# A change to a kernel

A Trainium2 kernel in raw Bass. Each change is traced through the code before it is run; then its result is given, and at the end why.

## The inputs

From the reference program:

~~~python
kernel_name = 'mk_gnn_preln_d2_gnn_r8_5cfd81'
~~~

The reference program's inputs, by name, type and shape:

~~~text
x: float32 [6250, 128]
src: int32 [206250]
dst: int32 [206250]
edge_attr_128: float32 [206250, 128]
edge_weight: float32 [206250]
L0_gnn_kernel: float32 [128, 128]
L0_gnn_bias: float32 [128]
L1_gnn_W_fwd: float32 [256, 128]
L1_gnn_b_fwd: float32 [128]
L1_gnn_W_back: float32 [256, 128]
L1_gnn_b_back: float32 [128]
L1_gnn_gamma: float32 [128]
L1_gnn_beta: float32 [128]
~~~

## The kernel

This version passes the check below. Parts that the changes do not touch are left out, as marked.

~~~python
from contextlib import ExitStack
import numpy as np
import concourse.bass as bass
from concourse import mybir
F32 = mybir.dt.float32
BF16 = mybir.dt.bfloat16
I16 = mybir.dt.int16
I32 = mybir.dt.int32
ALU = mybir.AluOpType
ACT = mybir.ActivationFunctionType
AX_X = mybir.AxisListType.X
N = 6250
E = 206250
F = 128
P = 128
NP, NT = 125, 50
J = 8
GE = P * J
NG = 2 * -(-E // (2 * GE))
EP = NG * GE
FULL = E // GE
EC = EP // P
ROWFULL, ROWTAIL = divmod(E, EC)
TAILP, TAILJ = divmod(E - FULL * GE, J)
PADKEY = N
SPARE = N + 1
ROWS = 6400
REC = 4
K = 4
LN_EPS = 1e-5
AGG_EPS = 1e-7
SLOPE = 0.01
WJ = 2 * J
SLOTS = 64
STEP = 4
NEAR = 16 * -(-(E // STEP + 1) // 16)
TILES = ROWS // P
HI = -(-N // P)
SUPER = TILES // 2
PAIRS = P
HH = 2 * HI
ROUND = 12582912.0
NODE_CUTS = (slice(0, 120), slice(120, NP))
EDGE_CUTS = (slice(0, 112), slice(112, ROWFULL))
def semaphores(nc, ctx, prefix):
    taken = []
    def sem(name):
        taken.append(nc.alloc_semaphore(prefix + name))
        return taken[-1]
    def clear():
        nc.clear_and_free_semaphores(taken)
        nc.all_engine_barrier()
    ctx.callback(clear)
    return sem
class Net:
    pass
def setup_and_degrees(nc, d):
    with ExitStack() as ctx:
        sb = lambda name, shape, dt=F32: ctx.enter_context(nc.sbuf_tensor(name, shape, dt))
        sem = semaphores(nc, ctx, "setup_")
        CUT = 10
# ... lines 62 to 67 left out
        rec = sb("rec", [P, NG, REC, J])
# ... lines 69 to 106 left out
        step = sem("step")
        stored = sem("stored")
        cleared = sem("cleared")
        AT, THEN = 20, 36
        SECTIONS = ((1, AT, "offsets"), (AT, THEN, "deviations"), (THEN, NG // 4, None))
        block = ctx.enter_context(nc.Block())
        @block.sync
        def _(sp):
# ... lines 115 to 139 left out
            sp.dma_start(groups(d.dst_offset), rel16[:]).then_inc(stored, 16)
            sp.dma_start(d.rec.rearrange("g p r -> p g r"), rec[:].rearrange("p g r j -> p g (r j)")).then_inc(stored, 16)
            sp.wait_ge(g_ready, 1)
            for cut in NODE_CUTS:
# ... lines 144 to 147 left out
        def _(pool):
            nc.gpsimd.memset(d.ident[:], 0.0).then_inc(ident_ready, 1)
            nc.gpsimd.memset(d.ones[:], 1.0).then_inc(iota_ready, 1)
            nc.gpsimd.iota(iota_i[:], pattern=[[1, P]], base=0, channel_multiplier=0).then_inc(iota_ready, 1)
            nc.gpsimd.iota(d.part_i[:], pattern=[[0, J]], base=0, channel_multiplier=1).then_inc(iota_ready, 1)
            pool.wait_ge(ident_ready, 1)
            nc.gpsimd.affine_select(out=d.ident[:], in_=d.ident[:], compare_op=ALU.not_equal, fill=1.0, base=0,
# ... lines 155 to 161 left out
        def _(act):
            act.wait_ge(x_in, 32)
            for t in range(NT):
                if t >= 2:
                    act.wait_ge(sums_ready, t - 1)
                nc.scalar.activation(scratch[:, t % 2, :], x[:, t, :], ACT.Copy, accum_out=stat[:, 0, t:t + 1]).then_inc(sums_ready, 1)
            act.wait_ge(mean_ready, 1)
            for t in range(NT):
                act.wait_ge(sums_ready, NT + t - 1)
                nc.scalar.activation(scratch[:, t % 2, :], x[:, t, :], ACT.Square, bias=stat[:, 0, t:t + 1], accum_out=stat[:, 1, t:t + 1]).then_inc(sums_ready, 1)
            act.wait_ge(var_ready, 1)
            nc.scalar.activation(stat[:, 2, :], stat[:, 1, :], ACT.Sqrt).then_inc(std_ready, 1)
# ... lines 174 to 179 left out
        def _(dve):
            count = [0]
            def link(ins):
                count[0] += 1
                ins.then_inc(done, 1)
                dve.wait_ge(done, count[0])
# ... lines 186 to 213 left out
            nc.vector.tensor_copy(w_parts[:, 2, :, :], twice(row_f[:]))
            nc.vector.tensor_copy(numbers[:], d.iota[:]).then_inc(parts_ready, 1)
            dve.wait_ge(parts_ready, 1)
            def offsets():
                dve.wait_ge(base_ready, 1)
                link(nc.vector.tensor_copy(base_b[:], spread[:, 0:NG]))
                nc.vector.tensor_copy(d.base_i[:], base_b[0:1, :])
                nc.vector.tensor_tensor(rel_f, dst_f, base_b[:].unsqueeze(2).to_broadcast([P, NG, J]), ALU.subtract).then_inc(rec_ready, 1)
                dve.wait_ge(rec_ready, 1)
                nc.vector.tensor_copy(rel16[:], rel_f).then_inc(rec_ready, 1)
# ... lines 224 to 228 left out
                dve.wait_ge(sums_ready, NT)
                nc.vector.tensor_scalar(stat[:, 0, :], stat[:, 0, :], -1.0 / F, None, ALU.mult).then_inc(mean_ready, 1)
            def deviations():
                dve.wait_ge(wide_summed, 1)
                nc.vector.tensor_scalar(d.windowed[:], spread[0:1, 256:257], 0.5, None, ALU.is_lt)
                dve.wait_ge(sums_ready, 2 * NT)
                nc.vector.tensor_scalar(stat[:, 1, :], stat[:, 1, :], 1.0 / F, LN_EPS, ALU.mult, ALU.add).then_inc(var_ready, 1)
                dve.wait_ge(std_ready, 1)
                link(nc.vector.reciprocal(stat[:, 1, :], stat[:, 2, :]))
                nc.vector.tensor_tensor(stat[:, 0, :], stat[:, 0, :], stat[:, 1, :], ALU.mult).then_inc(scale_ready, 1)
            def one_hots(i, h):
                n = 2 * i + h
                pair = lambda t, width: t[:, bass.ds(WJ * n, WJ), :].unsqueeze(2).to_broadcast([P, WJ, width // 2, 2])
                counted = lambda width: numbers[:, 0:width].rearrange("p (c two) -> p c two", two=2).unsqueeze(1).to_broadcast([P, WJ, width // 2, 2])
                for m, cols in enumerate((col_w[:, h, :, 3, :], col_hot[:, h, :, :])):
                    nc.vector.tensor_tensor(in_twos(cols), counted(NT), pair(col_of[:, m, :, :], NT), ALU.is_equal).then_inc(step, 1)
                    nc.vector.tensor_tensor(in_twos(row_hot[:, h, m, :, :]), counted(P), pair(row_of[:, m, :, :], P), ALU.is_equal)
                dve.wait_ge(step, 2 * n + 1)
                for part in range(3):
                    last = nc.vector.tensor_tensor(in_twos(col_w[:, h, :, part, :]), in_twos(col_w[:, h, :, 3, :]), pair(w_parts[:, part, :, :], NT), ALU.mult)
                last.then_inc(hot_ready, 1)
# ... lines 250 to 268 left out
            link(nc.vector.tensor_scalar(has_edge[:], deg[:], 0.0, None, ALU.is_gt))
            nc.vector.tensor_scalar(deg[:], deg[:], 1e-30, None, ALU.max).then_inc(var_ready, 1)
            dve.wait_ge(std_ready, 2)
            link(nc.vector.reciprocal(stat[:, 0, :], stat[:, 2, :]))
            link(nc.vector.tensor_tensor(d.dinv[:], stat[:, 0, :], has_edge[:], ALU.mult))
            dve.wait_ge(normed, NT)
            nc.vector.tensor_tensor(x[:], x[:], d.dinv[:].unsqueeze(2).to_broadcast([NP, NT, F]), ALU.mult).then_inc(g_ready, 1)
        @block.tensor
        def _(pe):
            def offsets():
                pe.wait_ge(rec_in, 16 * 3)
                pe.wait_ge(iota_ready, 3)
                nc.tensor.matmul(spread[:, 0:NG], d.ones[0:1, :], dst_f[0:1, :, 0], start=True, stop=True).then_inc(base_ready, 1)
                pe.wait_ge(wide_ready, 1)
                nc.tensor.matmul(spread[0:1, 256:257], wide[:, 2:3], d.ones[:, 0:1], start=True, stop=True).then_inc(wide_summed, 1)
            def chunks(i, h, first, last):
                pe.wait_ge(hot_ready, 2 * i + h + 1)
                for j in range(WJ):
                    ends = dict(start=first and j == 0, stop=last and j == WJ - 1)
                    nc.tensor.matmul(hist[:, 0:4 * NT], row_hot[:, h, 0, j, :], col_w[:, h, j, :, :].rearrange("p s n -> p (s n)"), **ends)
                    done_with = nc.tensor.matmul(hist_dst[:, 0:NT], row_hot[:, h, 1, j, :], col_hot[:, h, j, :], **ends)
                done_with.then_inc(hist_ready if last else hot_used, 1)
            chunks(0, 0, True, False)
            chunks(0, 1, False, False)
            for begin, end, then in SECTIONS:
                with pe.Fori(begin, end) as i:
                    chunks(i, 0, False, False)
                    chunks(i, 1, False, False)
                if then == "offsets":
                    offsets()
            chunks(NG // 4, 0, False, True)
def edge_pass(nc, d, name, rows_from, row_at, key_row, tables, weighted=False, attr=False, window_sums=False):
    width = tables[0].shape[1]
    windowed = row_at is None
    key_lin = (d.src_key, d.dst_key)[key_row]
    with ExitStack() as ctx:
        sb = lambda nm, shape, dt=F32: ctx.enter_context(nc.sbuf_tensor(f"{name}_{nm}", shape, dt))
        sem = semaphores(nc, ctx, name + "_")
        rec = sb("rec", [P, 2, REC, J])
        key_b = sb("key_b", [P, 2, P, J], I16)
        same = sb("same", [P, 2, J, P])
        earlier = sb("earlier", [P, J, P])
        before = sb("before", [P, J])
        to_f = sb("to_f", [P, J])
        to_i = sb("to_i", [P, 2, J], I32)
        pay = sb("pay", [P, 2, J, F])
        sums = sb("sums", [P, 2, J, width])
        if not windowed:
            at_i = sb("at_i", [P, 2, J], I32)
            rows = sb("rows", [P, 2, J, F])
        if attr:
            attrs = sb("attrs", [P, 2, J, F])
        if windowed:
            rel_b = sb("rel_b", [P, 2, P, J], BF16)
            window = sb("window", [P, 2, F])
            spread_hot = sb("spread_hot", [P, 2, J, P])
            sum_hot = sb("sum_hot", [P, 2, J, P])
        B = 4
        PAIR = J // 2
        bank, row_bank, win_bank = d.bank[0:B], d.bank[4:6], d.bank[6:8]
        rec_in = [sem(f"rec_in{h}") for h in range(2)]
        key_in = [sem(f"key_in{h}") for h in range(2)]
        at_in = [sem(f"at_in{h}") for h in range(2)]
        attr_in = [sem(f"attr_in{h}") for h in range(2)]
        tail_in = sem("tail_in")
        rel_in = [sem(f"rel_in{h}") for h in range(2)]
        window_in = [sem(f"window_in{h}") for h in range(2)]
        rows_in = [[sem(f"rows_in{h}_{j}") for j in range(J)] for h in range(2)] if not windowed else None
        spread_ready, same_ready, sum_ready = sem("spread_ready"), sem("same_ready"), sem("sum_ready")
        step, to_ready = sem("step"), sem("to_ready")
        row_ready = sem("row_ready")
        paid = sem("paid")
        summed = sem("summed")
        group_done = sem("group_done")
        window_added = sem("window_added")
        staged = sem("staged")
        turns, load_turns = sem("turns"), sem("load_turns")
        added = [sem(f"added{k}") for k in range(K)]
        per_table = J // K
        LAST = NG // 2 - 1
        block = ctx.enter_context(nc.Block())
        def loop(eng, half):
            half(0, 0, True)
            half(0, 1, True)
            with eng.Fori(1, LAST) as i:
                half(i, 0, False)
                half(i, 1, False)
            half(LAST, 0, False)
            half(LAST, 1, False)
        def group_at(g):
            return slice(g * GE, (g + 1) * GE) if isinstance(g, int) else bass.ds(g * GE, GE)
        @block.sync
        def _(sp):
            def half(i, h, first):
                g = 2 * i + h
                if not first:
                    sp.wait_ge(to_ready, g - 1)
                    sp.sem_inc(load_turns, 1)
                    sp.wait_ge(paid, J * (g - 1))
                    sp.sem_inc(load_turns, 1)
                everywhere = lambda a: a[group_at(g)].rearrange("(o e) -> o e", o=1).to_broadcast([P, GE])
                flat = lambda t: t[:, h, :, :].rearrange("p q j -> p (q j)")
                sp.dma_start(rec[:, h, :, :].rearrange("p r j -> p (r j)"),
                             d.rec[bass.ds(g, 1), :, :].rearrange("o p r -> (o p) r")).then_inc(rec_in[h], 16)
                if windowed:
                    sp.dma_start(flat(rel_b), everywhere(d.dst_offset)).then_inc(rel_in[h], 16)
                sp.dma_start(flat(key_b), everywhere(key_lin)).then_inc(key_in[h], 16)
                if not first:
                    sp.wait_ge(group_done, g - 1)
                    sp.sem_inc(load_turns, 1)
                if windowed:
                    base = sp.value_load(d.base_i[0:1, bass.ds(g, 1)], min_val=0, max_val=N)
                    sp.dma_start(window[:, h, :], rows_from[bass.ds(base, P), :]).then_inc(window_in[h], 16)
                if not windowed:
                    sp.dma_start(at_i[:, h, :], row_at[group_at(g)].rearrange("(p j) -> p j", j=J)).then_inc(at_in[h], 16)
                if attr and not (isinstance(g, int) and g == FULL):
                    sp.dma_start(flat(attrs), d.edge_attr[group_at(g), :].rearrange("(p j) f -> p (j f)", j=J)).then_inc(attr_in[h], 16)
                if attr and isinstance(g, int) and g == FULL:
                    at = g * GE + TAILP * J
                    sp.dma_start(flat(attrs[0:TAILP]), d.edge_attr[g * GE:at, :].rearrange("(p j) f -> p (j f)", j=J)).then_inc(attr_in[h], 16)
                    sp.dma_start(attrs[TAILP:TAILP + 1, h, 0:TAILJ, :].rearrange("p j f -> p (j f)"),
                                 d.edge_attr[at:E, :].rearrange("(p j) f -> p (j f)", p=1)).then_inc(tail_in, 16)
            loop(sp, half)
        @block.gpsimd
        def _(pool):
# ... lines 394 to 402 left out
                    pool.sem_inc(turns, 1)
                nc.gpsimd.indirect_dma_start(
                    out=rows[:, h, j, :], out_offset=None, in_=rows_from,
                    in_offset=bass.IndirectOffsetOnAxis(ap=at_i[:, h, j:j + 1], axis=0)).then_inc(rows_in[h][j], 16)
            def scatter(i, h, j, first):
                g = 2 * i + h
                if j == 0:
                    pool.wait_ge(to_ready, g + 1)
                if j % 2 == 0:
                    pool.wait_ge(staged, PAIR * g + j // 2 + 1)
                    for k in (j % K, j % K + 1):
                        if not (first and h == 0 and j < K):
                            pool.wait_ge(added[k], 16 * (per_table * g + j // K))
                    pool.sem_inc(turns, 1)
                nc.gpsimd.indirect_dma_start(
                    out=tables[j % K], out_offset=bass.IndirectOffsetOnAxis(ap=to_i[:, h, j:j + 1], axis=0),
                    in_=sums[:, h, j, :], in_offset=None, compute_op=ALU.add).then_inc(added[j % K], 16)
            for j in range(J):
                gather(0, 0, j, True)
            for j in range(J):
                gather(0, 1, j, True)
                scatter(0, 0, j, True)
            with pool.Fori(1, NG // 2) as i:
                for j in range(J):
                    gather(i, 0, j, False)
                    scatter(i - 1, 1, j, False)
                for j in range(J):
                    gather(i, 1, j, False)
                    scatter(i, 0, j, False)
            for j in range(J):
                scatter(LAST, 1, j, False)
            for k in range(K):
                pool.wait_ge(added[k], 16 * per_table * NG)
        @block.vector
        def _(dve):
            def add_window(g, h):
                dve.wait_ge(group_done, g + 1)
                base = dve.value_load(d.base_i[0:1, bass.ds(g, 1)], min_val=0, max_val=N)
                if not isinstance(g, int) or g > 0:
                    dve.wait_ge(window_added, g)
                at = bass.ds(base, P)
                nc.vector.tensor_tensor(d.attr_sums[:, at], d.attr_sums[:, at], win_bank[h][:, 0:P], ALU.add).then_inc(window_added, 1)
            def half(i, h, first):
                g = 2 * i + h
                dve.wait_ge(rec_in[h], 16 * (i + 1))
                if not first:
                    dve.wait_ge(group_done, g - 1)
                per_edge = lambda r: rec[:, h, r, :].unsqueeze(2).to_broadcast([P, J, P])
                by_chunk = lambda t: t[:, h, :, :].rearrange("p q j -> p j q")
                if windowed:
                    dve.wait_ge(rel_in[h], 16 * (i + 1))
                    nc.vector.tensor_tensor(spread_hot[:, h, :, :], by_chunk(rel_b), d.part[:, 0:1].unsqueeze(2).to_broadcast([P, J, P]), ALU.is_equal).then_inc(spread_ready, 1)
                dve.wait_ge(key_in[h], 16 * (i + 1))
                nc.vector.tensor_tensor(same[:, h, :, :], by_chunk(key_b), per_edge(key_row), ALU.is_equal).then_inc(same_ready, 1)
                if windowed:
                    nc.vector.tensor_tensor(sum_hot[:, h, :, :], d.iota[:].unsqueeze(1).to_broadcast([P, J, P]), per_edge(2),
                                            ALU.is_equal).then_inc(sum_ready, 1)
                dve.wait_ge(same_ready, g + 1)
                nc.vector.tensor_tensor(earlier[:], same[:, h, :, :], d.before_me[:].unsqueeze(1).to_broadcast([P, J, P]), ALU.mult).then_inc(step, 1)
                nc.vector.tensor_tensor(to_f[:], d.spare[:], rec[:, h, key_row, :], ALU.subtract)
                dve.wait_ge(step, 4 * g + 1)
                nc.vector.reduce_sum(before[:], earlier[:], AX_X).then_inc(step, 1)
                dve.wait_ge(step, 4 * g + 2)
                nc.vector.scalar_tensor_tensor(to_f[:], before[:], 0.0, to_f[:], ALU.is_gt, ALU.mult).then_inc(step, 1)
                dve.wait_ge(step, 4 * g + 3)
                nc.vector.tensor_tensor(to_f[:], to_f[:], rec[:, h, key_row, :], ALU.add).then_inc(step, 1)
                dve.wait_ge(step, 4 * g + 4)
                if not first:
                    for k in range(K):
                        dve.wait_ge(added[k], 16 * per_table * (g - 1))
                nc.vector.tensor_copy(to_i[:, h, :], to_f[:]).then_inc(to_ready, 1)
                dve.wait_ge(to_ready, g + 1)
                if windowed and not (first and h == 0):
                    add_window(g - 1, 1 - h)
            loop(dve, half)
            if windowed:
                add_window(NG - 1, 1)
        @block.tensor
        def _(pe):
            def half(i, h, first):
                g = 2 * i + h
                def spread(j):
                    if not windowed or j >= J:
                        return
                    if not (first and h == 0 and j < 2):
                        pe.wait_ge(paid, J * g + j - 1)
                    nc.tensor.matmul(row_bank[j % 2][:, 0:F], spread_hot[:, h, j, :], window[:, h, :], start=True, stop=True).then_inc(row_ready, 1)
                if windowed:
                    pe.wait_ge(spread_ready, g + 1)
                    pe.wait_ge(window_in[h], 16 * (i + 1))
                spread(0)
                spread(1)
                pe.wait_ge(same_ready, g + 1)
                if windowed:
                    pe.wait_ge(sum_ready, g + 1)
                    if not first:
                        pe.wait_ge(window_added, g - 1)
                if attr:
                    pe.wait_ge(attr_in[h], 16 * (i + 1))
                    if isinstance(i, int) and g == FULL:
                        pe.wait_ge(tail_in, 16)
                for j in range(J):
                    ends = dict(start=(j == 0), stop=(j == J - 1))
                    if window_sums:
                        nc.tensor.matmul(win_bank[h][:, 0:P], attrs[:, h, j, :], sum_hot[:, h, j, :], **ends)
                    pe.wait_ge(paid, J * g + j + 1)
                    if j % 2 == 0 and not (first and h == 0):
                        pe.wait_ge(staged, PAIR * (g - 1) + j // 2 + 1)
                    at = j % 2 * width
                    last = nc.tensor.matmul(bank[j // 2][:, at:at + F], same[:, h, j, :], pay[:, h, j, :], start=True, stop=True)
                    if attr:
                        last = nc.tensor.matmul(bank[j // 2][:, at + F:at + 2 * F], same[:, h, j, :], attrs[:, h, j, :], start=True, stop=True)
                    last.then_inc(summed, 1)
                    spread(j + 2)
                pe.wait_ge(summed, J * (g + 1))
                pe.sem_inc(group_done, 1)
            loop(pe, half)
        @block.scalar
        def _(act):
            def half(i, h, first):
                g = 2 * i + h
                def make_pay(j):
                    if j >= J:
                        return
                    if j == 0:
                        act.wait_ge(rec_in[h], 16 * (i + 1))
                        if not first:
                            act.wait_ge(group_done, g - 1)
                    if windowed:
                        act.wait_ge(row_ready, J * g + j + 1)
                        row = row_bank[j % 2][:, 0:F]
                    else:
                        act.wait_ge(rows_in[h][j], 16 * (i + 1))
                        row = rows[:, h, j, :]
                    if weighted:
                        nc.scalar.activation(pay[:, h, j, :], row, ACT.Copy, scale=rec[:, h, 3, j:j + 1]).then_inc(paid, 1)
                    else:
                        nc.scalar.copy(pay[:, h, j, :], row).then_inc(paid, 1)
                make_pay(0)
                for j in range(J):
                    make_pay(j + 1)
                    if j % 2 == 0:
                        continue
                    act.wait_ge(summed, J * g + j + 1)
                    if not first:
                        for k in (j % K - 1, j % K):
                            act.wait_ge(added[k], 16 * (per_table * (g - 2) + j // K + 1))
                    nc.scalar.copy(sums[:, h, j - 1:j + 1, :].rearrange("p j f -> p (j f)"), bank[j // 2][:, 0:2 * width]).then_inc(staged, 1)
            loop(act, half)
def gcn_nodes(nc, d):
    with ExitStack() as ctx:
        sb = lambda name, shape, dt=F32: ctx.enter_context(nc.sbuf_tensor("n1_" + name, shape, dt))
        sem = semaphores(nc, ctx, "n1_")
        HT = NT // 2
        PB = 3
        acc = sb("acc", [NP, NT, F])
        part = sb("part", [NP, PB, HT, F])
        x = sb("x", [NP, NT, F])
        scaled = sb("scaled", [NP, 2, F])
        accT = sb("accT", [F, 2, NP])
        squares = sb("squares", [NP, 2, F])
        w = sb("w", [F, F])
        bias = sb("bias", [NP, F])
        stat = sb("stat", [NP, 3, NT])
        EC = E // NP
        one = sb("one", [NP, EC])
        next_one = sb("next_one", [NP, EC])
        cnt_tp = sb("cnt_tp", [TILES, P])
        cnt_pt = sb("cnt_pt", [P, TILES])
        tile_cnt = sb("tile_cnt", [TILES, 1])
        tile_cnt_b = sb("tile_cnt_b", [TILES, P])
        after_me = sb("after_me", [P, P])
        start = sb("start", [P, TILES])
        near_row = sb("near_row", [P, TILES])
        near_row_i = sb("near_row_i", [P, TILES], I32)
        first_at = sb("first_at", [P, TILES])
        end_at = sb("end_at", [P, TILES])
        bad = sb("bad", [P, 2])
        near = sb("near", [P, TILES, SLOTS])
        hi = sb("hi", [P, TILES, SLOTS])
        outside = sb("outside", [P, TILES, SLOTS])
        place_bank, prod, small = d.bank[0:4], d.bank[5:7], d.bank[7]
        turned = (d.bank[4], d.bank[7])
        turned_at = lambda t: turned[t % 2][:, 0:NP]
        cnt_turn, start_bank, bad_sum = small[:, 0:TILES], small[:, P:P + TILES], small[0:1, 2 * P:2 * P + 1]
        batches = [(t, min(t + 4, SUPER)) for t in range(0, SUPER, 4)]
        acc_in = [sem(f"acc_in{r}") for r in range(2)]
        part_in = [sem(f"part_in{b}") for b in range(PB)]
        x_in, w_in, part_used, done = sem("x_in"), sem("w_in"), sem("part_used"), sem("done")
        turn_ready, accT_ready, prod_ready, prod_used = sem("turn_ready"), sem("accT_ready"), sem("prod_ready"), sem("prod_used")
# ... lines 593 to 603 left out
        def _(sp):
            def load_part(n):
                r, k = divmod(n, K)
                if n >= PB:
                    sp.wait_ge(part_used, n - PB + 1)
                for cut in NODE_CUTS:
                    sp.dma_start(part[cut, n % PB, :, :], half(nodes(d.tab_gcn[k]), r)[cut, :, 0:F]).then_inc(part_in[n % PB], 16)
            sp.dma_start(d.count_dst.rearrange("(p t) -> p t", p=NP), d.cnt_dst[:]).then_inc(cnt_stored, 16)
            for at, t in ((0, one), (1, next_one)):
                for cut in NODE_CUTS:
                    sp.dma_start(t[cut, :], d.dst_f[at:at + E].rearrange("(p c) -> p c", p=NP)[cut, :]).then_inc(dst_in, 16)
            for cut in NODE_CUTS:
                sp.dma_start(half(acc, 0)[cut], half(nodes(d.g), 0)[cut]).then_inc(acc_in[0], 16)
# ... lines 617 to 625 left out
            sp.dma_start(w[:], d.kernel).then_inc(w_in, 16)
            sp.dma_start(bias[:], d.bias.rearrange("(o f) -> o f", o=1).to_broadcast([NP, F])).then_inc(w_in, 16)
            for cut in NODE_CUTS:
                sp.dma_start(x[cut], nodes(d.x)[cut]).then_inc(x_in, 16)
# ... lines 630 to 643 left out
        def _(pool):
            pool.wait_ge(row_ready, 1)
            pool.sem_inc(turns, 1)
            for t in range(TILES):
                nc.gpsimd.indirect_dma_start(
                    out=near[:, t, :], out_offset=None, in_=d.near,
                    in_offset=bass.IndirectOffsetOnAxis(ap=near_row_i[:, t:t + 1], axis=0)).then_inc(near_in, 16)
        @block.vector
        def _(dve):
            count = [0]
            def link(ins):
                count[0] += 1
                ins.then_inc(done, 1)
                dve.wait_ge(done, count[0])
            def starts():
# ... lines 659 to 666 left out
                link(nc.vector.reduce_sum(tile_cnt[:], cnt_tp[:], AX_X))
                nc.vector.tensor_copy(tile_cnt_b[:], tile_cnt[:].to_broadcast([TILES, P])).then_inc(cnt_ready, 1)
                dve.wait_ge(cnt_turned, 1)
                nc.vector.tensor_copy(cnt_pt[:], cnt_turn).then_inc(cnt_copied, 1)
# ... lines 671 to 700 left out
            def add_up(r):
                dve.wait_ge(acc_in[r], 32)
                for n in range(r * K, (r + 1) * K):
                    dve.wait_ge(part_in[n % PB], 32 * (n // PB + 1))
                    nc.vector.tensor_tensor(half(acc, r), half(acc, r), part[:, n % PB, :, :], ALU.add).then_inc(part_used, 1)
                    dve.wait_ge(part_used, n + 1)
            def products(r):
                for t in range(r * HT, (r + 1) * HT):
                    dve.wait_ge(prod_ready, t + 1)
                    nc.vector.scalar_tensor_tensor(scaled[:, t % 2, :], prod[t % 2][0:NP, 0:F], d.dinv[:, t:t + 1], bias[:],
                                                   ALU.mult, ALU.add).then_inc(prod_used, 1)
                    dve.wait_ge(prod_used, t + 1)
                    nc.vector.scalar_tensor_tensor(x[:, t, :], scaled[:, t % 2, :], 0.0, x[:, t, :], ALU.max, ALU.add,
                                                   accum_out=stat[:, 0, t:t + 1]).then_inc(x1_ready, 1)
                dve.wait_ge(x1_ready, HT * (r + 1))
                here = slice(r * HT, (r + 1) * HT)
                nc.vector.tensor_scalar(stat[:, 0, here], stat[:, 0, here], -1.0 / F, None, ALU.mult).then_inc(mean_ready, 1)
            starts()
            add_up(0)
# ... lines 720 to 725 left out
            dve.wait_ge(squared, NT)
            nc.vector.tensor_scalar(stat[:, 1, :], stat[:, 1, :], 1.0 / F, LN_EPS, ALU.mult, ALU.add).then_inc(var_ready, 1)
            dve.wait_ge(std_ready, 1)
            link(nc.vector.reciprocal(stat[:, 1, :], stat[:, 2, :]))
            dve.wait_ge(mean_ready, 2)
            nc.vector.tensor_tensor(stat[:, 0, :], stat[:, 0, :], stat[:, 1, :], ALU.mult).then_inc(scale_ready, 1)
        @block.tensor
        def _(pe):
# ... lines 734 to 736 left out
            nc.tensor.matmul(start_bank, after_me[:], cnt_pt[:], start=True, stop=False)
            nc.tensor.matmul(start_bank, tile_cnt_b[:], after_me[0:TILES, 0:TILES], start=False, stop=True).then_inc(start_ready, 1)
            pe.wait_ge(bad_ready, 1)
            nc.tensor.matmul(bad_sum, bad[:, 0:1], d.ones[:, 0:1], start=True, stop=True).then_inc(bad_summed, 1)
            def turn(t):
                if t >= 2:
                    pe.wait_ge(accT_ready, t - 1)
                nc.tensor.transpose(turned_at(t), acc[:, t, :], d.ident[0:NP, 0:NP]).then_inc(turn_ready, 1)
            def tiles(r):
                pe.wait_ge(part_used, K * (r + 1))
                turn(r * HT)
                for t in range(r * HT, (r + 1) * HT):
                    if t + 1 < (r + 1) * HT:
                        turn(t + 1)
                    if t >= 2:
                        pe.wait_ge(prod_used, t - 1)
                    pe.wait_ge(accT_ready, t + 1)
                    nc.tensor.matmul(prod[t % 2][0:NP, 0:F], accT[:, t % 2, :], w[:], start=True, stop=True).then_inc(prod_ready, 1)
            pe.wait_ge(w_in, 32)
            tiles(0)
# ... lines 757 to 767 left out
        def _(act):
            def turns_of(r):
                for t in range(r * HT, (r + 1) * HT):
                    act.wait_ge(turn_ready, t + 1)
                    if t >= 2:
                        act.wait_ge(prod_ready, t - 1)
                    nc.scalar.copy(accT[:, t % 2, :], turned_at(t)).then_inc(accT_ready, 1)
            def square(r):
                act.wait_ge(mean_ready, r + 1)
                for t in range(r * HT, (r + 1) * HT):
                    if t >= 2:
                        act.wait_ge(squared, t - 1)
                    nc.scalar.activation(squares[:, t % 2, :], x[:, t, :], ACT.Square, bias=stat[:, 0, t:t + 1],
                                         accum_out=stat[:, 1, t:t + 1]).then_inc(squared, 1)
            turns_of(0)
            for n, (t0, t1) in enumerate(batches):
                for m, kept in enumerate((d.lo, d.hi)):
                    act.wait_ge(places_turned, 2 * n + m + 1)
                    nc.scalar.copy(kept[:, t0:t1, :].rearrange("p t q -> p (t q)"), place_bank[2 * m + n % 2][:, 0:(t1 - t0) * P]).then_inc(places_copied, 1)
            square(0)
            turns_of(1)
# ... lines 789 to 794 left out
def dense_sums(nc, d):
    with ExitStack() as ctx:
        sb = lambda nm, shape, dt=F32: ctx.enter_context(nc.sbuf_tensor("ds_" + nm, shape, dt))
        sem = semaphores(nc, ctx, "ds_")
        QN = WJ
        GOES = PAIRS // QN
        PB = 4
        BATCHES = PAIRS // PB
        PER_GO = QN // PB
        HB = 4
        BLOCKS = -(-HI // HB)
        CHUNK = 10
        CHUNKS = TILES // CHUNK
        POOL_CHUNKS = 2
# ... lines 809 to 820 left out
        B = len(pair_bank)
# ... lines 822 to 835 left out
        FIRST_GO = {1: 2, 2: 3, 4: 4, 5: 5, 6: 6, 8: 7}
        AHEAD_GO = {10: 0, 11: 1}
        wide = lambda b: min(HB, HI - b * HB)
        def cut_chunk(eng, ops, c, link):
            tiles = slice(c * CHUNK, (c + 1) * CHUNK)
            h1 = src_sums[:, c * CHUNK * F:(c + 1) * CHUNK * F].rearrange("p (t f) -> p t f", f=F)
            eng.wait_ge(h1_in[c], 16)
            link(ops.tensor_copy(parts[:, tiles, 0, :], h1))
            link(ops.tensor_tensor(h1, h1, parts[:, tiles, 0, :], ALU.subtract))
            link(ops.tensor_copy(parts[:, tiles, 1, :], h1))
            ops.tensor_tensor(parts[:, tiles, 2, :], h1, parts[:, tiles, 1, :], ALU.subtract).then_inc(parts_ready[c], 1)
            eng.wait_ge(parts_ready[c], 1)
            ops.memset(src_sums[:, c * CHUNK * F:(c + 1) * CHUNK * F], 0.0).then_inc(src_zeroed, 1)
        def loop(eng, pair_of_tiles, head=1, peeled=0):
            for i in range(head):
                pair_of_tiles(i, 0, i == 0, False)
                pair_of_tiles(i, 1, i == 0, False)
            last = SUPER // 2 - peeled
            with eng.Fori(head, last) as i:
                pair_of_tiles(i, 0, False, False)
                pair_of_tiles(i, 1, False, False)
            for i in range(last, SUPER // 2):
                pair_of_tiles(i, 0, False, False)
                pair_of_tiles(i, 1, False, False)
            pair_of_tiles(SUPER // 2, 0, False, True)
# ... lines 861 to 889 left out
            def link(ins):
                count[0] += 1
                ins.then_inc(cut, 1)
                pool.wait_ge(cut, count[0])
# ... lines 894 to 913 left out
        def _(dve):
            count = [0]
            def link(ins):
                count[0] += 1
                ins.then_inc(done, 1)
                dve.wait_ge(done, count[0])
            def one_hots(t, odd, go, first=False):
# ... lines 921 to 930 left out
                nc.vector.tensor_tensor(in_twos(lo_hot[:, go % 2, :, :]), counted(P), per_place(0, P), ALU.is_equal)
                nc.vector.tensor_tensor(in_twos(hi_hot[:, go % 2, :, :]), counted(HH), per_place(1, HH), ALU.is_equal).then_inc(hot_ready, 1)
            nc.vector.tensor_copy(ident_b[:], d.ident[:]).then_inc(ready, 1)
            link(nc.vector.tensor_copy(numbers[:], d.iota[:]))
# ... lines 935 to 958 left out
            def pairs(t, h, batch, first=False):
                go, at = divmod(batch, PER_GO)
                if at == 0:
                    pe.wait_ge(hot_ready, GOES * t + go + 1)
                if not (first and batch < B):
                    back = B if batch >= B else batch + BATCHES - max(n for n in range(BATCHES) if n % B == batch)
                    pe.wait_ge(pair_copied, BATCHES * t + batch - back + 1)
                for c in range(PB):
                    q = at * PB + c
                    last = nc.tensor.matmul(pair_bank[batch % B][:, c * HH:(c + 1) * HH], lo_hot[:, go % 2, q, :], hi_hot[:, go % 2, q, :],
                                            start=True, stop=True)
                last.then_inc(pair_ready, 1)
# ... lines 971 to 976 left out
                def turn(b):
                    if b >= BLOCKS:
                        return
                    u, v = BLOCKS * t + b, (BLOCKS * h + b) % 2
                    if not (first and h == 0 and b < 2):
                        pe.wait_ge(turn_copied, u - 1)
                    for half in range(2):
                        for k in range(wide(b)):
                            at = (half * HB + k) * P
                            ins = nc.tensor.transpose(turn_bank[v][:, at:at + P], counts[:, h, b * HB + k, half, :], ident_b[:])
                    ins.then_inc(turn_ready, 1)
# ... lines 988 to 1019 left out
        def _(act):
            def keep_counts(t, h, batch, first=False):
                if batch == 0 and not first:
                    act.wait_ge(back_ready, BLOCKS * (t - 1))
                act.wait_ge(pair_ready, BATCHES * t + batch + 1)
                to = counts[:, h, :, :, :].rearrange("p t b q -> p (t b) q")[:, :, batch * PB:(batch + 1) * PB]
                nc.scalar.copy(to, pair_bank[batch % B][:, 0:PB * HH].rearrange("p (c k) -> p k c", c=PB)).then_inc(pair_copied, 1)
            for batch in range(BATCHES):
                keep_counts(0, 0, batch, first=True)
            def copies(i, h, first, last):
                t = 2 * i + h
                def keep_turned(b):
                    if b >= BLOCKS:
                        return
                    u, v = BLOCKS * t + b, (BLOCKS * h + b) % 2
                    act.wait_ge(turn_ready, u + 1)
                    if not (first and h == 0 and b < 2):
                        act.wait_ge(back_ready, u - 1)
                    n = wide(b) * P
                    nc.scalar.copy(turned[:, v, :, 0:n], turn_bank[v].rearrange("p (b q) -> p b q", b=2)[:, :, 0:n]).then_inc(turn_copied, 1)
                keep_turned(0)
                for b in range(BLOCKS):
# ... lines 1042 to 1046 left out
                if not first:
                    act.wait_ge(row_stored[h], 16 * i)
                nc.scalar.copy(row_stage[:, h, :], row_bank[:, 0:2 * P]).then_inc(row_copied, 1)
            loop(act, copies)
def clear_tables(nc, tables):
    with ExitStack() as ctx:
        sem = semaphores(nc, ctx, "clear_")
        zeroed, cleared = sem("zeroed"), sem("cleared")
        CUT = 5
        zeros = ctx.enter_context(nc.sbuf_tensor("clear_zeros", [P, ROWS // P // CUT * 2 * F], F32))
        block = ctx.enter_context(nc.Block())
        @block.gpsimd
        def _(pool):
            nc.gpsimd.memset(zeros[:], 0.0).then_inc(zeroed, 1)
        @block.sync
        def _(sp):
            sp.wait_ge(zeroed, 1)
            for t in tables:
                view = t.rearrange("(p q r) c -> p q (r c)", p=P, q=CUT)
                for q in range(CUT):
                    sp.dma_start(view[:, q, :], zeros[:, 0:view.shape[2]]).then_inc(cleared, 16)
            sp.wait_ge(cleared, 16 * CUT * len(tables))
def turn_tables(nc, d, name, tables, outs):
    with ExitStack() as ctx:
        sb = lambda nm, shape, dt=F32: ctx.enter_context(nc.sbuf_tensor(f"{name}_{nm}", shape, dt))
        sem = semaphores(nc, ctx, name + "_")
        M = len(outs)
        part = sb("part", [P, K, M * F])
# ... lines 1075 to 1081 left out
        def _(sp):
            def block_of_rows(b):
                at = bass.ds(b * P, P)
                for k in range(K):
                    sp.dma_start(part[:, k, :], tables[k][at, 0:M * F]).then_inc(loaded, 16)
                sp.wait_ge(folded, M * (b + 1))
                sp.sem_inc(store_turns, 1)
                for m, out in enumerate(outs):
                    sp.dma_start(out[:, at], stage[:, m, :]).then_inc(stored, 16)
            block_of_rows(0)
            with sp.Fori(1, ROWS // P) as b:
# ... lines 1093 to 1095 left out
        def _(dve):
            with dve.Fori(0, ROWS // P) as b:
                dve.wait_ge(loaded, 16 * K * (b + 1))
                nc.vector.reduce_sum(total[:], part[:].rearrange("p k f -> p f k"), AX_X).then_inc(added, 1)
        @block.tensor
        def _(pe):
            with pe.Fori(0, ROWS // P) as b:
                pe.wait_ge(added, b + 1)
                for m in range(M):
                    last = nc.tensor.transpose(turn[m][:, 0:P], total[:, m * F:(m + 1) * F], d.ident[:])
                last.then_inc(turned, 1)
        @block.scalar
        def _(act):
            def keep(b, first):
                act.wait_ge(turned, b + 1)
                if not first:
                    act.wait_ge(stored, 16 * M * b)
                for m in range(M):
                    nc.scalar.copy(stage[:, m, :], turn[m][:, 0:P]).then_inc(folded, 1)
            keep(0, True)
            with act.Fori(1, ROWS // P) as b:
                keep(b, False)
def load_sums(nc, d):
    with ExitStack() as ctx:
        sem = semaphores(nc, ctx, "load_")
# ... lines 1121 to 1124 left out
        def _(sp):
            sp.dma_start(d.src_sums[:, 0:N], d.src_t[:, 0:N]).then_inc(loaded, 16)
            for h in range(2):
                sp.dma_start(d.src_attr_half(h), d.table_half(0, h)).then_inc(acc_in, 16)
            for k in range(1, K):
                for h in range(2):
                    if k >= 2:
                        sp.wait_ge(part_used, 2 * (k - 2) + h + 1)
                    sp.dma_start(d.part_half(h), d.table_half(k, h)).then_inc(part_in[h], 16)
            sp.wait_ge(part_used, 2 * (K - 1))
            sp.dma_start(d.attr_by_dst[:, 0:N], d.attr_t[:, 0:N]).then_inc(loaded, 16)
            sp.wait_ge(loaded, 32)
        @block.vector
        def _(dve):
            dve.wait_ge(acc_in, 32)
            for k in range(1, K):
                for h in range(2):
                    dve.wait_ge(part_in[h], 16 * k)
                    if k >= 2:
                        dve.wait_ge(part_used, 2 * (k - 2) + h + 1)
                    nc.vector.tensor_tensor(d.src_attr_half(h), d.src_attr_half(h), d.part_half(h), ALU.add).then_inc(part_used, 1)
def last_nodes(nc, d):
    with ExitStack() as ctx:
        sb = lambda name, shape, dt=F32: ctx.enter_context(nc.sbuf_tensor("n2_" + name, shape, dt))
        sem = semaphores(nc, ctx, "n2_")
# ... lines 1150 to 1162 left out
        B = len(prod)
        HT = NT // 2
        SKEW = HT + 4
# ... lines 1166 to 1176 left out
        def _(sp):
            for m, a in enumerate((d.w_back[F:2 * F, :], d.w_back[0:F, :], d.w_fwd[F:2 * F, :], d.w_fwd[0:F, :])):
                sp.dma_start(w[:, m, :], a).then_inc(w_in, 16)
            for m, a in enumerate((d.b_back, d.b_fwd, d.gamma, d.beta)):
                sp.dma_start(per_feature[:, m, :], a.rearrange("(o f) -> o f", o=1).to_broadcast([NP, F])).then_inc(w_in, 16)
            sp.dma_start(row_sums[:], d.row_t[:, 0:N]).then_inc(row_in, 16)
            for cut in NODE_CUTS:
# ... lines 1184 to 1192 left out
        def _(pool):
            pool.wait_ge(w_in, 16 * 8)
            pool.wait_ge(x1_in, 32)
            nc.gpsimd.tensor_tensor(x1[:], x1[:], per_feature[:, 3, :].unsqueeze(1).to_broadcast([NP, NT, F]), ALU.add).then_inc(beta_added, 1)
        @block.vector
        def _(dve):
            count = [0]
            def link(ins):
                count[0] += 1
                ins.then_inc(done, 1)
                dve.wait_ge(done, count[0])
# ... lines 1204 to 1206 left out
            def add_biases(t):
                dve.wait_ge(prod_ready, t + 1)
                nc.vector.scalar_tensor_tensor(biased[:, t % 2, :], per_feature[:, 0, :], d.cnt_src[:, t:t + 1], prod[t % B][0:NP, 0:F],
                                               ALU.mult, ALU.add).then_inc(prod_used, 1)
            for r in range(2):
                for t in range(r * HT, (r + 1) * HT):
                    add_biases(t)
                    dve.wait_ge(prod_used, t + 1)
                    nc.vector.scalar_tensor_tensor(agg[:, t, :], per_feature[:, 1, :], d.cnt_dst[:, t:t + 1], biased[:, t % 2, :],
                                                   ALU.mult, ALU.add).then_inc(agg_ready, 1)
                    dve.wait_ge(agg_ready, t + 1)
                    nc.vector.scalar_tensor_tensor(leaky[:, t % 2, :], agg[:, t, :], SLOPE, agg[:, t, :], ALU.mult, ALU.max).then_inc(leaky_ready, 1)
                    dve.wait_ge(leaky_ready, t + 1)
                    if t == 0:
                        dve.wait_ge(h1_in, 32)
                    nc.vector.scalar_tensor_tensor(agg[:, t, :], leaky[:, t % 2, :], per_count[:, t:t + 1], h1[:, t, :], ALU.mult, ALU.add,
                                                   accum_out=stat[:, 0, t:t + 1]).then_inc(sum_ready, 1)
                dve.wait_ge(sum_ready, HT * (r + 1))
                here = slice(r * HT, (r + 1) * HT)
                nc.vector.tensor_scalar(stat[:, 0, here], stat[:, 0, here], -1.0 / F, None, ALU.mult).then_inc(mean_ready, 1)
            dve.wait_ge(squared, NT)
            nc.vector.tensor_scalar(stat[:, 1, :], stat[:, 1, :], 1.0 / F, LN_EPS, ALU.mult, ALU.add).then_inc(var_ready, 1)
            dve.wait_ge(std_ready, 1)
            link(nc.vector.reciprocal(stat[:, 1, :], stat[:, 2, :]))
            dve.wait_ge(mean_ready, 2)
            nc.vector.tensor_tensor(stat[:, 0, :], stat[:, 0, :], stat[:, 1, :], ALU.mult).then_inc(scale_ready, 1)
            dve.wait_ge(beta_added, 1)
            dve.wait_ge(scale_ready, 1)
# ... lines 1235 to 1237 left out
            for n, r in enumerate((1, 0)):
                if r == 0:
                    dve.wait_ge(normed, HT)
                nc.vector.tensor_tensor(half(agg, r), half(agg, r), per_feature[:, 2, :].unsqueeze(1).to_broadcast([NP, HT, F]), ALU.mult).then_inc(scaled, 1)
                dve.wait_ge(scaled, n + 1)
                nc.vector.tensor_tensor(half(agg, r), half(agg, r), half(x1, r), ALU.add).then_inc(out_ready, 1)
        @block.tensor
        def _(pe):
            def turn(t):
                if t >= NT:
                    return
                if t >= 2:
                    pe.wait_ge(turn_copied, t - 1)
                nc.tensor.transpose(turned[t % 2][:, 0:NP], d.src_attr[:, t, :], d.ident[0:NP, 0:NP]).then_inc(turn_ready, 1)
# ... lines 1252 to 1267 left out
            def square(t):
                act.wait_ge(mean_ready, t // HT + 1)
                if t >= 2:
                    act.wait_ge(squared, t - 1)
                nc.scalar.activation(squares[:, t % 2, :], agg[:, t, :], ACT.Square, bias=stat[:, 0, t:t + 1],
                                     accum_out=stat[:, 1, t:t + 1]).then_inc(squared, 1)
# ... lines 1274 to 1287 left out
def program(nc, d):
    dram = lambda name, shape, dt=F32: nc.dram_tensor(name, shape, dt).ap()
# ... lines 1290 to 1293 left out
    d.rec = dram("edge_records", (NG, P, REC * J))
# ... lines 1295 to 1301 left out
    with ExitStack() as ctx:
        sb = lambda name, shape, dt=F32: ctx.enter_context(nc.sbuf_tensor(name, shape, dt))
# ... lines 1304 to 1308 left out
        d.iota = sb("iota", [P, P])
        d.part_i = sb("part_i", [P, J], I32)
        d.part = sb("part", [P, J])
        d.before_me = sb("before_me", [P, P])
# ... lines 1313 to 1318 left out
        d.bank = [ctx.enter_context(nc.psum_tensor(f"bank{b}", [P, 512], F32)) for b in range(8)]
        with nc.sbuf_tensor("attr_sums", [F, ROWS], F32) as d.attr_sums:
# ... lines 1321 to 1327 left out
        with ExitStack() as inner:
            wide = lambda name, shape: inner.enter_context(nc.sbuf_tensor(name, shape, F32))
# ... lines 1330 to 1332 left out
            HT = NT // 2
# ... lines 1334 to 1347 left out
INPUTS = {"x": "x", "src": "src", "dst": "dst", "edge_attr_128": "edge_attr", "edge_weight": "w", "L0_gnn_kernel": "kernel",
          "L0_gnn_bias": "bias", "L1_gnn_W_fwd": "w_fwd", "L1_gnn_b_fwd": "b_fwd", "L1_gnn_W_back": "w_back",
          "L1_gnn_b_back": "b_back", "L1_gnn_gamma": "gamma", "L1_gnn_beta": "beta"}
def kernel(**inputs):
# ... lines 1352 to 1356 left out
    for name, short in INPUTS.items():
        a = np.ascontiguousarray(inputs[name])
        arrays[f"in_{name}"] = a
        d.__dict__[short] = nc.dram_tensor(f"in_{name}", a.shape, mybir.dt.from_np(a.dtype), kind="ExternalInput").ap()
    d.out = nc.dram_tensor("out", (N, F), F32, kind="ExternalOutput").ap()
# ... lines 1362 to 1364 left out
~~~

## The check

Each version is built for the chip and then run in the instruction-level simulator with its race detector on. The run must end, and the outputs must be finite and agree with the reference within bounds. A version can fail by a data race, a semaphore race, a deadlock, NaN or inf, wrong values, a read of memory that it has not written, or a refusal by the build. The simulator fills memory that was never written with NaN and refuses most reads of bytes that still belong to an earlier tile.

## Change 1, to the kernel above

~~~diff
--- before.py
+++ after.py
@@ -323,9 +323,10 @@
             window = sb("window", [P, 2, F])
             spread_hot = sb("spread_hot", [P, 2, J, P])
             sum_hot = sb("sum_hot", [P, 2, J, P])
-        B = 4
+        B = 2
         PAIR = J // 2
         bank, row_bank, win_bank = d.bank[0:B], d.bank[4:6], d.bank[6:8]
+        iota_ps, before_me_ps = d.bank[2][:, 0:P], d.bank[2][:, P:2 * P]
         rec_in = [sem(f"rec_in{h}") for h in range(2)]
         key_in = [sem(f"key_in{h}") for h in range(2)]
         at_in = [sem(f"at_in{h}") for h in range(2)]
@@ -335,7 +336,7 @@
         window_in = [sem(f"window_in{h}") for h in range(2)]
         rows_in = [[sem(f"rows_in{h}_{j}") for j in range(J)] for h in range(2)] if not windowed else None
         spread_ready, same_ready, sum_ready = sem("spread_ready"), sem("same_ready"), sem("sum_ready")
-        step, to_ready = sem("step"), sem("to_ready")
+        step, to_ready, consts = sem("step"), sem("to_ready"), sem("consts")
         row_ready = sem("row_ready")
         paid = sem("paid")
         summed = sem("summed")
@@ -442,6 +443,9 @@
                     dve.wait_ge(window_added, g)
                 at = bass.ds(base, P)
                 nc.vector.tensor_tensor(d.attr_sums[:, at], d.attr_sums[:, at], win_bank[h][:, 0:P], ALU.add).then_inc(window_added, 1)
+            nc.vector.tensor_copy(iota_ps, d.iota[:]).then_inc(consts, 1)
+            nc.vector.tensor_copy(before_me_ps, d.before_me[:]).then_inc(consts, 1)
+            dve.wait_ge(consts, 2)
             def half(i, h, first):
                 g = 2 * i + h
                 dve.wait_ge(rec_in[h], 16 * (i + 1))
@@ -451,22 +455,24 @@
                 by_chunk = lambda t: t[:, h, :, :].rearrange("p q j -> p j q")
                 if windowed:
                     dve.wait_ge(rel_in[h], 16 * (i + 1))
-                    nc.vector.tensor_tensor(spread_hot[:, h, :, :], by_chunk(rel_b), d.part[:, 0:1].unsqueeze(2).to_broadcast([P, J, P]), ALU.is_equal).then_inc(spread_ready, 1)
+                    nc.vector.tensor_scalar(spread_hot[:, h, :, :], by_chunk(rel_b), d.part[:, 0:1], None, ALU.is_equal).then_inc(spread_ready, 1)
                 dve.wait_ge(key_in[h], 16 * (i + 1))
-                nc.vector.tensor_tensor(same[:, h, :, :], by_chunk(key_b), per_edge(key_row), ALU.is_equal).then_inc(same_ready, 1)
+                for j in range(J):
+                    last = nc.vector.tensor_scalar(same[:, h, j, :], key_b[:, h, :, j], rec[:, h, key_row, j:j + 1], None, ALU.is_equal)
+                last.then_inc(same_ready, 1)
                 if windowed:
-                    nc.vector.tensor_tensor(sum_hot[:, h, :, :], d.iota[:].unsqueeze(1).to_broadcast([P, J, P]), per_edge(2),
+                    nc.vector.tensor_tensor(sum_hot[:, h, :, :], iota_ps.unsqueeze(1).to_broadcast([P, J, P]), per_edge(2),
                                             ALU.is_equal).then_inc(sum_ready, 1)
-                dve.wait_ge(same_ready, g + 1)
-                nc.vector.tensor_tensor(earlier[:], same[:, h, :, :], d.before_me[:].unsqueeze(1).to_broadcast([P, J, P]), ALU.mult).then_inc(step, 1)
                 nc.vector.tensor_tensor(to_f[:], d.spare[:], rec[:, h, key_row, :], ALU.subtract)
-                dve.wait_ge(step, 4 * g + 1)
-                nc.vector.reduce_sum(before[:], earlier[:], AX_X).then_inc(step, 1)
-                dve.wait_ge(step, 4 * g + 2)
+                for j in range(J):
+                    last = nc.vector.scalar_tensor_tensor(earlier[:, j, :], key_b[:, h, :, j], rec[:, h, key_row, j:j + 1], before_me_ps,
+                                                          ALU.is_equal, ALU.mult, accum_out=before[:, j:j + 1])
+                last.then_inc(step, 1)
+                dve.wait_ge(step, 3 * g + 1)
                 nc.vector.scalar_tensor_tensor(to_f[:], before[:], 0.0, to_f[:], ALU.is_gt, ALU.mult).then_inc(step, 1)
-                dve.wait_ge(step, 4 * g + 3)
+                dve.wait_ge(step, 3 * g + 2)
                 nc.vector.tensor_tensor(to_f[:], to_f[:], rec[:, h, key_row, :], ALU.add).then_inc(step, 1)
-                dve.wait_ge(step, 4 * g + 4)
+                dve.wait_ge(step, 3 * g + 3)
                 if not first:
                     for k in range(K):
                         dve.wait_ge(added[k], 16 * per_table * (g - 1))
@@ -506,12 +512,12 @@
                     if window_sums:
                         nc.tensor.matmul(win_bank[h][:, 0:P], attrs[:, h, j, :], sum_hot[:, h, j, :], **ends)
                     pe.wait_ge(paid, J * g + j + 1)
-                    if j % 2 == 0 and not (first and h == 0):
-                        pe.wait_ge(staged, PAIR * (g - 1) + j // 2 + 1)
+                    if j % 2 == 0 and not (first and h == 0 and j // 2 < B):
+                        pe.wait_ge(staged, PAIR * g + j // 2 + 1 - B)
                     at = j % 2 * width
-                    last = nc.tensor.matmul(bank[j // 2][:, at:at + F], same[:, h, j, :], pay[:, h, j, :], start=True, stop=True)
+                    last = nc.tensor.matmul(bank[j // 2 % B][:, at:at + F], same[:, h, j, :], pay[:, h, j, :], start=True, stop=True)
                     if attr:
-                        last = nc.tensor.matmul(bank[j // 2][:, at + F:at + 2 * F], same[:, h, j, :], attrs[:, h, j, :], start=True, stop=True)
+                        last = nc.tensor.matmul(bank[j // 2 % B][:, at + F:at + 2 * F], same[:, h, j, :], attrs[:, h, j, :], start=True, stop=True)
                     last.then_inc(summed, 1)
                     spread(j + 2)
                 pe.wait_ge(summed, J * (g + 1))
@@ -547,7 +553,7 @@
                     if not first:
                         for k in (j % K - 1, j % K):
                             act.wait_ge(added[k], 16 * (per_table * (g - 2) + j // K + 1))
-                    nc.scalar.copy(sums[:, h, j - 1:j + 1, :].rearrange("p j f -> p (j f)"), bank[j // 2][:, 0:2 * width]).then_inc(staged, 1)
+                    nc.scalar.copy(sums[:, h, j - 1:j + 1, :].rearrange("p j f -> p (j f)"), bank[j // 2 % B][:, 0:2 * width]).then_inc(staged, 1)
             loop(act, half)
 def gcn_nodes(nc, d):
     with ExitStack() as ctx:
~~~

### Trace

1. Hunks in order.
- `B = 4` becomes `B = 2`. `bank` is now `d.bank[0:2]`, and `iota_ps`, `before_me_ps` are columns 0:128 and 128:256 of `d.bank[2]`.
- A new semaphore `consts` is taken.
- Two DVE copies fill bank 2, each with an increment, then `dve.wait_ge(consts, 2)`.
- `spread_hot` is made by `tensor_scalar` with pointer scalar `d.part[:, 0:1]`.
- `same` is made by 8 `tensor_scalar` calls, with `same_ready` on the last.
- `sum_hot` reads `iota_ps`. The wait on `same_ready`, the `earlier` multiply and the `reduce_sum` go.
- 8 `scalar_tensor_tensor` calls with `accum_out=before[:, j:j + 1]` come in, and `step` counts 3 per group.
- The PE staging wait uses `j // 2 + 1 - B`; the PE bank index uses `j // 2 % B`, and so does the ACT copy.

2. Bank 2 ownership. In this pass PE writes banks 0 and 1, `row_bank` is 4 and 5, `win_bank` is 6 and 7. Only DVE touches bank 2. Could a previous phase still be using it? Each phase's `clear()` ends in `nc.all_engine_barrier()`, so the earlier phase is over. The two copies write 4-byte F32, the dtype the Trainium skill's PSUM page requires of a VectorE write. Together they take 1 KiB of a 2 KiB bank. No matmul lands there later, so the data stays.

3. Who writes the sources? `d.iota` and `d.before_me` were already read by DVE in the old body of this function, under the same names and without a wait, so they are complete at entry; their writers lie partly in lines left out. The new copies read the same bytes no earlier than after the same block entry. `dve.wait_ge(consts, 2)` stands before `loop(dve, half)`, so every PSUM read follows both writes.

4. Operand legality. `sum_hot` has one PSUM tensor and one SBUF tensor. The `scalar_tensor_tensor` has `key_b[:, h, :, j]` (int16, SBUF), an fp32 `[P, 1]` scalar in SBUF, and `before_me_ps` in PSUM. That is one PSUM tensor input, the allowed maximum. All operands start at partition 0, so no quadrant mismatch arises. Shapes: `key_b[:, h, :, j]` is [128, 128] with step 8 elements, matching `same[:, h, j, :]` and `earlier[:, j, :]`. `rel_b` by chunk is [128, 8, 128], matching `spread_hot[:, h]`.

5. Values. Old `same[p, j, q]` was `key_b[p, q, j] == rec[p, key_row, j]`, and the new one is identical. Keys reach at most about 6251, exact from int16. `earlier` is (equal) times `before_me[p, q]`, also as before. Does `accum_out` sum when op1 is `mult`? Kept uses in `products` and `last_nodes` have op1 `add` and yield plain sums, which does not separate a fixed sum from reduction by op1. The Trainium skill does not say for this instruction. Reduced by multiplication, `before` would be 0 and duplicates would go to real rows. A plain sum of the output is the natural reading, but this remains open.

6. DVE order. The subtract into `to_f` is issued first, then 8 accumulating calls, and the last raises `step`. For g=0 the waits are 1, 2, 3; for g=5 they are 16, 17, 18; for g=NG-1 they end at 3·NG. Three increments per group match. Does waiting on the last call cover `before[:, 0:7]` and `to_f`? The PSUM page gives VectorE a strict FIFO queue, and the kept `one_hots` raises `hot_ready` only on its third multiply for outputs PE reads. The [P,1] stale-read hazard is met by `dve.wait_ge(step, 3 * g + 1)` before `before` is read.

7. Removed wait. `dve.wait_ge(same_ready, g + 1)` protected DVE's read of `same`. The new calls read `key_b` and `rec`, whose loads are covered by `key_in[h]` and `rec_in[h]` waits. PE still has `pe.wait_ge(same_ready, g + 1)`. Rewriting `same[:, h]` for g is held by `dve.wait_ge(group_done, g - 1)`, after PE finished g-2.

8. Reuse of inputs and scratch. SP reloads `key_b[h]` for g after `sp.wait_ge(to_ready, g - 1)`, meaning group g-2's `to_i` copy finished, which follows all its `key_b` reads. `earlier`, `before` and `to_f` are single buffers; the end-of-group `dve.wait_ge(to_ready, g + 1)` closes their reuse.

9. Two-bank rotation. Let s = 4g + j//2. As 4 is even, bank j//2 % 2 equals s % 2. Before pair s, PE needs the copy of pair s-2, so `staged >= s-1`. The code waits for `4g + j//2 + 1 - 2`, the same.
- g=0: pairs 0 and 1 skip; j=4 waits 1; j=6 waits 2.
- g=1: j=0 waits 3, j=2 waits 4, j=4 waits 5.
- g=NG-1, j=6: waits 4·NG-2, below the final 4·NG.
ACT copies `bank[j // 2 % B]` after `summed >= J*g+j+1`, when both halves are complete. PE's next pair goes to the other bank, so no collision follows. With `attr`, `2 * width` is 512 columns, one full bank.

10. Can the tighter wait lock up? PE at j=4 needs copy 4g+1. ACT does `make_pay(2)` first, needing `spread(2)`, which PE issued after j=0. ACT then needs `summed` 8g+2, given after PE's j=1. PE at j=6 needs copy 4g+2; ACT does `make_pay(4)` (`spread(4)` issued after j=2), then needs `summed` 8g+4. For the next group's j=0, copy 4g+3 needs `make_pay(6)`, with `spread(6)` issued after j=4. None waits on the later PE work.

11. Does the scatter chain close a cycle? ACT staging group g waits `added` of g-2. Those scatters need `to_ready` g-1 and the staging of g-2, both already past. The gather before them is for g-1; its waits are left out, but its index load needs `group_done` g-2 only, already reached while PE works on g. The DVE `added` wait also concerns g-2. No cycle appears.

12. Semaphores. `consts` is one more per pass, rises only to 2, and is in the cleared list. Count stays below 60 of 256. `B` and `PAIR` have no other visible use in `edge_pass`.

13. Weighing. No definite fault was found. The riskiest new access is PE's earlier reuse of banks 0 and 1, closed by `pe.wait_ge(staged, PAIR * g + j // 2 + 1 - B)`. The constants in bank 2 are closed by `dve.wait_ge(consts, 2)`. The remaining doubt is the reduction meaning of `accum_out` with `ALU.mult`. The forecast is that the version passes.

Verdict before the run: it passes the check (chance of passing: 84 in 100).

### Result

The version passed the check. It also gave the right result on a Trainium2 chip.

## Why change 1 passed

A near version failed with a data race:

~~~text
PsumBankConflict: PSUM bank conflict (core 0): DVE READ(bank6) and the earlier PE WRITE(bank6) both use PSUM bank 6, partitions 0-31, and nothing orders them: the earlier instruction is PE instruction #3249 and engine DVE is only synchronized with PE instructions through #3234.
Prior Instruction I-1966 :  PE Matmult out=[dt.float32@bank6_set:[[512, 128], [1, 128]]] in=[dt.float32@gw_sum_hot_set+384:[[2048, 128], [1, 128]], dt.float32@gw_attrs_set+384:[[2048, 128], [1, 128]]] start_tensor_calc=False stop_tensor_calc=False tile_size=(128, 128) tile_position=(0, 0) 
[cut]
~~~

From that version to this one:

~~~diff
--- before.py
+++ after.py
@@ -324,8 +324,8 @@
             spread_hot = sb("spread_hot", [P, 2, J, P])
             sum_hot = sb("sum_hot", [P, 2, J, P])
-        B = 4
+        B = 2
         PAIR = J // 2
         bank, row_bank, win_bank = d.bank[0:B], d.bank[4:6], d.bank[6:8]
-        iota_ps, before_me_ps = win_bank[0][:, P:2 * P], win_bank[1][:, P:2 * P]
+        iota_ps, before_me_ps = d.bank[2][:, 0:P], d.bank[2][:, P:2 * P]
         rec_in = [sem(f"rec_in{h}") for h in range(2)]
         key_in = [sem(f"key_in{h}") for h in range(2)]
@@ -513,10 +513,10 @@
                         nc.tensor.matmul(win_bank[h][:, 0:P], attrs[:, h, j, :], sum_hot[:, h, j, :], **ends)
                     pe.wait_ge(paid, J * g + j + 1)
-                    if j % 2 == 0 and not (first and h == 0):
-                        pe.wait_ge(staged, PAIR * (g - 1) + j // 2 + 1)
+                    if j % 2 == 0 and not (first and h == 0 and j // 2 < B):
+                        pe.wait_ge(staged, PAIR * g + j // 2 + 1 - B)
                     at = j % 2 * width
-                    last = nc.tensor.matmul(bank[j // 2][:, at:at + F], same[:, h, j, :], pay[:, h, j, :], start=True, stop=True)
+                    last = nc.tensor.matmul(bank[j // 2 % B][:, at:at + F], same[:, h, j, :], pay[:, h, j, :], start=True, stop=True)
                     if attr:
-                        last = nc.tensor.matmul(bank[j // 2][:, at + F:at + 2 * F], same[:, h, j, :], attrs[:, h, j, :], start=True, stop=True)
+                        last = nc.tensor.matmul(bank[j // 2 % B][:, at + F:at + 2 * F], same[:, h, j, :], attrs[:, h, j, :], start=True, stop=True)
                     last.then_inc(summed, 1)
                     spread(j + 2)
@@ -554,5 +554,5 @@
                         for k in (j % K - 1, j % K):
                             act.wait_ge(added[k], 16 * (per_table * (g - 2) + j // K + 1))
-                    nc.scalar.copy(sums[:, h, j - 1:j + 1, :].rearrange("p j f -> p (j f)"), bank[j // 2][:, 0:2 * width]).then_inc(staged, 1)
+                    nc.scalar.copy(sums[:, h, j - 1:j + 1, :].rearrange("p j f -> p (j f)"), bank[j // 2 % B][:, 0:2 * width]).then_inc(staged, 1)
             loop(act, half)
 def gcn_nodes(nc, d):
~~~

The easiest place to break is where the PSUM constants live. DVE reads `iota_ps` and `before_me_ps` in every windowed half, while PE may still be one group behind: `dve.wait_ge(group_done, g - 1)` only shows group g-2 finished.

The near version put `iota_ps` in `win_bank[0]`, which is `d.bank[6]`. There PE accumulates `win_bank[h][:, 0:P]`. Its message names a PE write to bank 6 from `gw_sum_hot_set+384` (h=0, j=3), with DVE synchronized only through PE #3234, not #3249. The DVE read is likely the `sum_hot` instruction reading `iota_ps`; `add_window`, the other bank 6 reader, waits for `group_done` first. The columns are disjoint, but by the PSUM page and the message the unit is bank and 32-partition quadrant, so disjoint columns do not help.

Here `d.bank[2][:, 0:P]` and `d.bank[2][:, P:2 * P]` sit in a bank no other engine uses in `edge_pass`. It is free because `B = 2` and `bank[j // 2 % B]` keep the products in banks 0 and 1. That reuse is held by `pe.wait_ge(staged, PAIR * g + j // 2 + 1 - B)`: pair s waits for s-1 copies, so the copy of pair s-2 is done. `dve.wait_ge(consts, 2)` orders the fills. Before the change, both constants were read from SBUF.

The trace in hindsight. The forecast was right. Step 2 decided it, by showing that only DVE touches bank 2; step 9 showed that squeezing the products into two banks is ordered. Step 11 is false where it says the index load "needs group_done g-2 only": for group g-1, SP also waits earlier for `to_ready` g-2 and `paid` J * (g-2). No cycle follows from those. Step 12 is false where it says `PAIR` has no other visible use in `edge_pass`: `scatter` waits `staged` for `PAIR * g + j // 2 + 1`. `PAIR` keeps its value and `staged` still rises four times per group, so that wait stays right. Step 5's doubt is settled by the simulator and chip results: `accum_out` with `ALU.mult` gave right values. Step 3 rested partly on left-out writers of `d.iota` and `d.before_me`, and step 11 on left-out gather waits.

To carry over. When constants are moved into PSUM, check every other engine's use of that whole bank and quadrant, not just the columns. If the bank was freed by rotating another buffer over fewer banks, recount that rotation's wait.
